# A change to a kernel

A Trainium2 kernel in raw Bass. Each change is traced through the code before it is run; then its result is given, and at the end why.

## The inputs

From the reference program:

~~~python
kernel_name = 'mk_macaron_d2_jaxref_r4_6ea76e'
~~~

The reference program's inputs, by name, type and shape:

~~~text
L0_attn_x: float32 [8, 1024, 256]
L0_attn_w_qkv: float32 [256, 768]
L0_attn_w_out: float32 [256, 256]
L0_attn_b_out: float32 [256]
L0_ffn_Wr: float32 [256, 8]
L0_ffn_br: float32 [8]
L0_ffn_W_up: float32 [4, 256, 682]
L0_ffn_b_up: float32 [4, 682]
L0_ffn_W_down: float32 [8, 682, 256]
L0_ffn_b_down: float32 [8, 256]
L1_attn_ln_gamma: float32 [256]
L1_attn_ln_beta: float32 [256]
L1_attn_in_proj_w: float32 [1024, 256]
L1_attn_conv_w: float32 [512, 1, 4]
L1_attn_conv_b: float32 [512]
L1_attn_x_proj_w: float32 [96, 512]
L1_attn_dt_proj_w: float32 [512, 64]
L1_attn_dt_proj_b: float32 [512]
L1_attn_A_log: float32 [512, 16]
L1_attn_D: float32 [512]
L1_attn_out_proj_w: float32 [256, 512]
L1_ffn_W_r: float32 [256, 256]
L1_ffn_W_k: float32 [256, 256]
L1_ffn_W_v: float32 [256, 256]
L1_ffn_mu_r: float32 [256]
L1_ffn_mu_k: float32 [256]
~~~

## The kernel

This version passes the check below. Parts that the changes do not touch are left out, as marked.

~~~python
import concourse.bass as bass
from concourse import mybir
from contextlib import ExitStack
fp32 = mybir.dt.float32
bf16 = mybir.dt.bfloat16
i32 = mybir.dt.int32
ACT = mybir.ActivationFunctionType
ALU = mybir.AluOpType
AX = mybir.AxisListType
P = 128
B, L, D = 8, 1024, 256
N_TOK = B * L
# ... lines 13 to 15 left out
BANK = 512
# ... lines 17 to 23 left out
def hold(eng, sem, value, passed):
    eng.wait_ge(sem, value)
    eng.sem_inc(passed, 1)
class Link:
    def __init__(self, eng, sem):
        self.eng, self.sem, self.base, self.n = eng, sem, 0, 0
    def at(self, base):
        self.base, self.n = base, 0
# ... lines 32 to 35 left out
    def wait(self):
        self.eng.wait_ge(self.sem, self.base + self.n)
# ... lines 38 to 48 left out
    def sb(self, name, shape, dt=fp32):
        return self.ctx.enter_context(self.nc.sbuf_tensor(f"{self.stage}_{name}", shape, dt))
    def ps(self, name, shape, dt=fp32):
        return self.ctx.enter_context(self.nc.psum_tensor(f"{self.stage}_{name}", shape, dt))
    def sem(self, name):
        self.all_sems.append(self.nc.alloc_semaphore(f"{self.stage}_{name}"))
        return self.all_sems[-1]
# ... lines 56 to 59 left out
def norm_stats(dve, link, x, stats, mv, stats_ready, passed):
    for t in range(LT):
        link.inc(dve.bn_stats(stats[:, t, :], x[:, t, :]))
    hold(dve, link.sem, link.base + link.n, passed)
    for t in range(LT):
        ins = dve.bn_aggr(mv[:, t, :], stats[:, t, :])
# ... lines 66 to 71 left out
        ins = dve.tensor_scalar(xn[:, t, :], x[:, t, :], mv[:, t, 0:1], rstd[:, t:t + 1],
                                ALU.subtract, ALU.mult)
# ... lines 74 to 90 left out
def moe_router(nc, tag, x_in, x_out, xn_dram, Wr, br, consts, logit):
    with ExitStack() as ctx:
# ... lines 93 to 106 left out
        consts_loaded = a.sem("consts_loaded")
# ... lines 108 to 112 left out
        d_step, g_step, passed = a.sem("d_step"), a.sem("g_step"), a.sem("passed")
        with nc.Block() as block:
            @block.sync
            def _(sp):
                for dst, src in ((ident[:, :], consts["ident"]),
                                 (wr[:, :, :], Wr.rearrange("(h p) e -> p h e", p=P)),
                                 (brb[:, :], br.rearrange("(o e) -> o e", o=1).to_broadcast([P, E]))):
                    sp.dma_start(dst, src).then_inc(consts_loaded, 16)
# ... lines 121 to 152 left out
            def _(pe):
                pe.wait_ge(consts_loaded, 16 * 3)
# ... lines 155 to 167 left out
            def _(dve):
                link = Link(dve, d_step)
                dve.wait_ge(consts_loaded, 16 * 3)
# ... lines 171 to 185 left out
def moe_choose(nc, tag, xn_dram, st_dram, consts, logit, slots):
    with ExitStack() as ctx:
# ... lines 188 to 196 left out
        S = a.sb("S", [P, E, TILES])
# ... lines 198 to 223 left out
        consts_loaded = a.sem("consts_loaded")
# ... lines 225 to 232 left out
        with nc.Block() as block:
            @block.sync
            def _(sp):
                for dst, src in ((ident[:, :], consts["ident"]), (same16[:, :], consts["same16"]),
                                 (below16[:, :], consts["below16"]), (pcol[:, :], consts["pcol"]),
                                 (trow[:, :], consts["trow"])):
                    sp.dma_start(dst, src).then_inc(consts_loaded, 16)
# ... lines 240 to 253 left out
            def _(pe):
                pe.wait_ge(consts_loaded, 16 * 5)
# ... lines 256 to 279 left out
            def _(dve):
                link = Link(dve, d_step)
                dve.wait_ge(consts_loaded, 16 * 5)
# ... lines 283 to 342 left out
def moe_ffn(nc, tag, x_out, xn_dram, Wup, bup, Wdown, bdown, consts, slots):
    HALF, HT = 512, 4
    IT = 2 * GS
    with ExitStack() as ctx:
# ... lines 347 to 368 left out
        gate_ready, bu_ready, passed = a.sem("gate_ready"), a.sem("bu_ready"), a.sem("passed")
        with nc.Block() as block:
            @block.sync
            def _(sp):
                sp.dma_start(ident[:, :], consts["ident"]).then_inc(ident_loaded, 16)
                sp.dma_start(bu_all[:, :, :].rearrange("p g f -> p (g f)"), bup).then_inc(bu_loaded, 16)
                with sp.Fori(0, NG) as i:
                    sp.wait_ge(up_ready, i * IT * FT)
                    sp.dma_start(wup[:, :, :], Wup.rearrange("g (h p) f -> g p h f", p=P)[i]).then_inc(wup_loaded, 16)
                    for x in range(GS):
                        sp.wait_ge(down_ready, (i * IT + 2 * x) * 2)
                        for dst, src in ((wdn[:, 0:FT - 1, :], Wdown[:, 0:(FT - 1) * P, :].rearrange("e (j p) d -> e p j d", p=P)),
                                         (wdn[0:FR, FT - 1, :], Wdown[:, (FT - 1) * P:F, :]),
                                         (wdn[FR:FR + 1, FT - 1, :], bdown.rearrange("e (o d) -> e o d", o=1))):
                            sp.dma_start(dst, src[GS * i + x]).then_inc(wdn_loaded, 16)
            @block.gpsimd
            def _(pool):
                pool.memset(mid[0][:, FT - 1, :], 1.0).then_inc(ones_ready, 1)
                pool.memset(mid[1][:, FT - 1, :], 1.0).then_inc(ones_ready, 1)
                def gather(i, m, first):
                    n, x, u = i * IT + m, m // 2, m % 2
                    if m % 2 == 0:
                        if not first or x:
# ... lines 392 to 394 left out
                        hold(pool, idx_ready, GS * i + x + 1, passed)
                    if not first or m >= 2:
                        pool.wait_ge(psT_ready, DH * (n - 1))
                        hold(pool, gate_ready, n - 1, passed)
# ... lines 399 to 403 left out
                def add(n, m):
                    x, u = m // 2, m % 2
                    pool.wait_ge(y_ready, 2 * n + 2)
                    for j in range(HT):
                        k = HT * (m % 2) + j
                        hold(pool, y_added, 16 * (HT * n + j), passed)
# ... lines 410 to 412 left out
                def group(i, first=False):
                    for m in range(IT):
                        gather(i, m, first)
                        if not first or m >= 2:
                            add(i * IT + m - 2, (m - 2) % IT)
                group(0, first=True)
# ... lines 419 to 424 left out
            def _(act):
                act.wait_ge(ones_ready, 2)
                act.wait_ge(bu_loaded, 16)
                def group(i, first=False):
# ... lines 429 to 431 left out
                    for m in range(IT):
                        n, u = i * IT + m, m % 2
                        if not first or m >= 2:
# ... lines 435 to 440 left out
                group(0, first=True)
# ... lines 442 to 444 left out
            def _(dve):
# ... lines 446 to 452 left out
                def scale(n, m):
                    u = m % 2
                    dve.wait_ge(gate_ready, n + 1)
                    if isinstance(n, int) and n < 2:
# ... lines 457 to 465 left out
                def group(i, first=False, last=False):
                    for m in range(IT):
                        if not (last and m == IT - 1):
                            take(i + (m + 1) // IT, (m + 1) % IT)
                        if not first or m:
                            scale(i * IT + m - 1, (m - 1) % IT)
                take(0, 0)
                group(0, first=True)
                with dve.Fori(1, NG - 1) as i:
                    group(i)
                group(NG - 1, last=True)
                scale(NG * IT - 1, IT - 1)
            @block.tensor
            def _(pe):
                def turn(i, m):
                    n, u = i * IT + m, m % 2
                    pe.wait_ge(g_loaded[u], 16 * HT * (2 * i + m // 2 + 1))
                    for h in range(DH):
                        pe.wait_ge(gT_ready, DH * n if isinstance(n, int) and not n else DH * (n - 1) + h + 1)
# ... lines 485 to 487 left out
                def up(i, m):
# ... lines 489 to 491 left out
                    for f in range(FT):
                        r = P if f < FT - 1 else FR
                        if not (isinstance(n, int) and n == 0 and f < 3):
# ... lines 495 to 499 left out
                def down(i, m):
# ... lines 501 to 503 left out
                    for k in range(2):
                        pe.wait_ge(y_ready, 0 if isinstance(n, int) and not n else 2 * (n - 1) + k + 1)
# ... lines 506 to 512 left out
                def group(i, first=False, last=False):
                    for m in range(IT):
                        up(i, m)
                        if not (last and m == IT - 1):
                            turn(i + (m + 1) // IT, (m + 1) % IT)
                        if not first or m:
# ... lines 519 to 521 left out
                group(0, first=True)
                with pe.Fori(1, NG - 1) as i:
                    group(i)
                group(NG - 1, last=True)
                down(NG - 1, IT - 1)
NH, HD = 16, 16
GH = 4
GROUPS = B * NH // GH
HG = NH // GH
AUG = 2 * HD
PARTS = 3
QREP = (3, 2, 1)
SK = 6 * HD
def qkv(nc, tag, x_in, qs, ks, vs, Wqkv, consts):
    with ExitStack() as ctx:
# ... lines 537 to 549 left out
        va = [a.sb(f"va{u}", [P, HG, LT, GH, AUG]) for u in range(2)]
# ... lines 551 to 553 left out
        consts_loaded = a.sem("consts_loaded")
# ... lines 555 to 560 left out
        d_step, g_step, passed = a.sem("d_step"), a.sem("g_step"), a.sem("passed")
        QP = 2 * DH * 2
        with nc.Block() as block:
            @block.sync
            def _(sp):
                sp.dma_start(ident[:, :], consts["ident"]).then_inc(consts_loaded, 16)
                sp.dma_start(w[:, :, :], Wqkv.rearrange("(h p) e -> p h e", p=P)).then_inc(consts_loaded, 16)
                with sp.Fori(0, B // 2) as i:
                    for u in range(2):
                        sp.wait_ge(xn_ready, 2 * i)
                        sp.dma_start(xt[u][:, :, :], rows(x_in, 2 * i + u)).then_inc(x_loaded[u], 16)
                        for c in range(QP):
                            n = (2 * i + u) * QP + c
                            sp.wait_ge(part3, n + 1)
                            src = (qs, ks)[c // 4].rearrange("b k (h p) t -> b h k p t", p=P)
                            for k in range(PARTS):
                                dst = src[2 * i + u][(c // 2) % 2][k]
                                sp.dma_start(dst[:, (c % 2) * BANK:(c % 2 + 1) * BANK],
                                             part[c % 4][k][:, :]).then_inc(part_stored[c % 4], 16)
                        sp.wait_ge(v_copied, (2 * i + u) * 4 + 4)
                        sp.dma_start(vs.rearrange("b g p r -> b p g r")[2 * i + u],
# ... lines 582 to 607 left out
            def _(pool):
# ... lines 609 to 612 left out
                with pool.Fori(0, B // 2) as i:
                    for u in range(2):
                        b = 2 * i + u
                        link.at(b + 3)
                        hold(pool, stats_ready, b + 1, passed)
# ... lines 618 to 623 left out
            def _(pe):
                pe.wait_ge(consts_loaded, 32)
# ... lines 626 to 648 left out
            def _(dve):
                link = Link(dve, d_step)
                dve.wait_ge(g_step, 3)
                with dve.Fori(0, B // 2) as i:
                    for u in range(2):
# ... lines 654 to 656 left out
                        norm_stats(dve, link, xt[u], stats[u], mv[u], stats_ready, passed)
# ... lines 658 to 664 left out
                            dve.tensor_tensor(rest[c % 4][:, :], psQ[c % 4][:, :], part[c % 4][0][:, :],
                                              ALU.subtract).then_inc(rest1, 1)
                        dve.wait_ge(v_stored[u], 16 * i)
                        for c in range(LT // 2):
                            dve.wait_ge(v_ready, 4 * b + c + 1)
                            for g in range(HG):
                                ins = dve.tensor_copy(
# ... lines 672 to 684 stand in the diff
        NW = 8
        wt = [a.sb(f"wt{k}", [P, BANK]) for k in range(NW)]
        mx = a.sb("mx", [P, GH * LT])
        mrest = a.sb("mrest", [P, GH * LT])
# ... lines 689 to 694 stand in the diff
        psE = [a.ps(f"psE{k}", [P, BANK]) for k in range(2)]
        psO = a.ps("psO", [P, L])
        consts_loaded, ones_ready = a.sem("consts_loaded"), a.sem("ones_ready")
        loaded = a.sems("loaded", HG)
        m_ready, m_used = a.sem("m_ready"), a.sem("m_used")
# ... lines 700 to 705 stand in the diff
        NU = len(UNITS)
        NE = NU * GH
        TILES_M = [(x, j) for j in reversed(range(LT)) for x in range(GH)]
        total_e, total_m = sum(q1 - q0 for _, q0, q1 in UNITS), sum(j + 1 for _, j in TILES_M)
        plan, done, k = [], 0, 0
# ... lines 711 to 725 stand in the diff
                for h in range(1, HG + 1):
# ... lines 727 to 740 stand in the diff
                    row = 0
                    for p, rep in enumerate(QREP):
                        for r in range(rep):
                            for dst, src, which in ((qst, qs, p), (kst, ks, r)):
                                v = src[:, which, heads, :].rearrange("b (x d) t -> b d x t", d=HD)[b]
                                sp.dma_start(dst[hg][row:row + HD, :, :], v).then_inc(loaded[hg], 16)
                            row += HD
                    sp.dma_start(va[hg][:, :, :, :].rearrange("p t h a -> p (t h a)"), vs[:, hg][b]).then_inc(loaded[hg], 16)
                def maxima(g, hg):
                    sp.wait_ge(m_used, base(g))
                    n = GH * LT
                    for p in range(PARTS):
                        sp.dma_start(qst[hg][SK + p:SK + p + 1, :, :].rearrange("o x (j t) -> o (x j) t", t=P),
                                     mT[p * n:(p + 1) * n, :]).then_inc(m_loaded, 16)
                def store(g, b, hg):
                    u = hg % 2
                    hold(sp, on_ready, g + 1, passed)
                    for x in range(GH):
                        sp.dma_start(oT[b][(hg * GH + x) * HD:(hg * GH + x + 1) * HD, :],
                                     on[u][AUG * x:AUG * x + HD, :]).then_inc(o_stored[u], 16)
                def step(g, b, hg, first=False, last=False):
                    if not isinstance(g, int) or g + HG - 1 < GROUPS:
                        if not first:
                            hold(sp, w_used, NU * g, passed)
                        load(b + (hg + HG - 1) // HG, (hg + HG - 1) % HG)
                    if not last:
                        maxima(g + 1, (hg + 1) % HG)
                    if not first:
                        store(g - 1, b if hg else b - 1, (hg - 1) % HG)
                for hg in range(HG - 1):
                    load(0, hg)
                maxima(0, 0)
                all_steps(sp, step)
                store(GROUPS - 1, B - 1, HG - 1)
                for u in range(2):
                    sp.wait_ge(o_stored[u], 16 * GH * GROUPS // 2)
            @block.gpsimd
            def _(pool):
                for u in range(HG):
# ... lines 780 to 786 stand in the diff
                    for hg in range(HG):
                        output(HG * b + hg, b, hg)
                for hg in range(HG):
                    output(HG * (B - 1) + hg, B - 1, hg)
            @block.scalar
            def _(act):
                def copy_o(g, hg):
                    act.wait_ge(w_used, NU * (g + 1))
                    act.wait_ge(on_ready, g if hg == 0 else g - 1)
                    act.copy(oS[hg % 2][:, :], psO[:, :]).then_inc(o_copied, 1)
                def step(g, b, hg, first=False, last=False):
                    for n, (kt, q0, q1) in enumerate(UNITS):
                        k = NU * g + n
                        if not first or n >= 2:
                            act.wait_ge(w_used, k - 1)
                        for x in range(GH):
                            act.wait_ge(e_ready, k * GH + x + 1)
                            act.activation(wt[(n * GH + x) % NW][:, 0:q1 - q0], psE[x % 2][:, 0:q1 - q0], ACT.Exp,
                                           scale=HD ** -0.5).then_inc(w_ready, 1)
                        if n == 0 and not first:
                            copy_o(g - 1, (hg - 1) % HG)
                all_steps(act, step)
                copy_o(GROUPS - 1, HG - 1)
            @block.vector
            def _(dve):
                link = Link(dve, d_step)
                def maximum(start, parity, n, k):
                    x, j = TILES_M[k]
                    dve.wait_ge(m_ready, start + n + 1)
                    dve.tensor_reduce(mx[:, x * LT + j:x * LT + j + 1], psM[(parity + n) % 2][:, 0:(j + 1) * P],
                                      AX.X, ALU.max).then_inc(m_used, 1)
                def parts(start, parity, n, g):
                    link.at(3 * g)
                    dve.wait_ge(m_used, start + n)
                    link.step(dve.tensor_scalar(mp[:, 0, :], mx[:, :], -1.0, None, ALU.mult))
                    link.step(dve.scalar_tensor_tensor(mrest[:, :], mx[:, :], -1.0, mp[:, 0, :], ALU.mult, ALU.subtract))
                    link.step(dve.tensor_copy(mp[:, 1, :], mrest[:, :]))
                    dve.tensor_tensor(mp[:, 2, :], mrest[:, :], mp[:, 1, :], ALU.subtract).then_inc(mp_ready, 1)
# ... lines 825 to 850 stand in the diff
                    x, j = TILES_M[k]
                    ps = psM[(parity + n) % 2]
                    if not isinstance(start, int) or start + n >= 2:
                        pe.wait_ge(m_used, start + n - 1)
                    for c in range(0, (j + 1) * P, BANK):
                        r = min(BANK, (j + 1) * P - c)
                        diag = c + r == (j + 1) * P
                        ins = pe.matmul(ps[:, c:c + r], qst[hg][0:SK, x, j * P:(j + 1) * P], kst[hg][0:SK, x, c:c + r],
                                        start=True, stop=not diag)
                        if diag:
                            ins = pe.matmul(ps[:, c + r - P:c + r], identb[:, :], later_k[:, :], start=False, stop=True)
                    ins.then_inc(m_ready, 1)
                def parts(start, parity, n, g):
                    pe.wait_ge(mp_ready, g + 1)
# ... lines 865 to 877 stand in the diff
                        if not first or n or x >= 2:
                            pe.wait_ge(w_ready, (NU * g + n) * GH + x - 1)
                        diag = q0 == kt * P
                        ins = pe.matmul(psE[x % 2][:, 0:q1 - q0], kst[hg][0:SK + PARTS, x, kt * P:(kt + 1) * P],
                                        qst[hg][0:SK + PARTS, x, q0:q1], start=True, stop=not diag)
                        if diag:
                            ins = pe.matmul(psE[x % 2][:, 0:P], identb[:, :], later_q[:, :], start=False, stop=True)
                        ins.then_inc(e_ready, 1)
                def values(g, hg, n):
                    kt, q0, q1 = UNITS[n]
                    pe.wait_ge(w_ready, (NU * g + n + 1) * GH)
                    for x in range(GH):
                        ins = pe.matmul(psO[AUG * x:AUG * (x + 1), q0:q1], va[hg][:, kt, x, :],
                                        wt[(n * GH + x) % NW][:, 0:q1 - q0], start=(kt == 0),
# ... lines 892 to 898 stand in the diff
                    for n in range(NU):
# ... lines 900 to 917 stand in the diff
                    maximum(0, 0, k, k, 0)
# ... lines 919 to 925 stand in the diff
        w = a.sb("w", [P, DH, D])
        bb = a.sb("bb", [P, D])
        xt = [a.sb(f"xt{u}", [P, LT, D]) for u in range(2)]
        o = [a.sb(f"o{u}", [P, DH, L]) for u in range(2)]
        y = [a.sb(f"y{u}", [P, LT, D]) for u in range(2)]
        ps = [a.ps(f"ps{k}", [P, 2, D]) for k in range(4)]
        consts_loaded = a.sem("consts_loaded")
        x_loaded, o_loaded, y_stored = a.sems("x_loaded"), a.sems("o_loaded"), a.sems("y_stored")
        ps_ready, xb_ready, y_ready = a.sem("ps_ready"), a.sem("xb_ready"), a.sem("y_ready")
        with nc.Block() as block:
            @block.sync
            def _(sp):
                sp.dma_start(w[:, :, :], Wout.rearrange("(h p) e -> p h e", p=P)).then_inc(consts_loaded, 16)
                sp.dma_start(bb[:, :], bout.rearrange("(o e) -> o e", o=1).to_broadcast([P, D])).then_inc(consts_loaded, 16)
                with sp.Fori(0, B // 2) as i:
                    for u in range(2):
                        sp.wait_ge(y_ready, 4 * 2 * i)
                        sp.dma_start(xt[u][:, :, :], rows(x_in, 2 * i + u)).then_inc(x_loaded[u], 16)
                        sp.dma_start(o[u][:, :, :], oT.rearrange("b (h p) t -> b p h t", p=P)[2 * i + u]).then_inc(o_loaded[u], 16)
# ... lines 945 to 953 left out
            def _(pool):
                pool.wait_ge(consts_loaded, 32)
                with pool.Fori(0, B // 2) as i:
                    for u in range(2):
                        pool.wait_ge(x_loaded[u], 16 * i + 16)
                        pool.wait_ge(y_stored[u], 16 * i)
                        pool.tensor_tensor(y[u][:, :, :], xt[u][:, :, :],
                                           bb[:, :].rearrange("p (o d) -> p o d", o=1).to_broadcast([P, LT, D]),
                                           ALU.add).then_inc(xb_ready, 1)
            @block.tensor
            def _(pe):
                pe.wait_ge(consts_loaded, 32)
# ... lines 966 to 985 left out
def channel_mix(nc, tag, x_in, x_out, WrT, WkT, WvT, mu, consts):
    with ExitStack() as ctx:
# ... lines 988 to 1000 left out
        before = a.sb("before", [P, 2, DH, L])
# ... lines 1002 to 1011 left out
        consts_loaded = a.sem("consts_loaded")
# ... lines 1013 to 1019 left out
        d_step, g_step, passed = a.sem("d_step"), a.sem("g_step"), a.sem("passed")
# ... lines 1021 to 1026 left out
        with nc.Block() as block:
            @block.sync
            def _(sp):
                for dst, src in ((ident[:, :], consts["ident"]), (mus[:, :, :].rearrange("p a h -> p (a h)"), mu),
                                 *((d_[:, :, :], s_.rearrange("(h p) d -> p h d", p=P))
                                   for d_, s_ in ((wr, WrT), (wk, WkT), (wv, WvT)))):
                    sp.dma_start(dst, src).then_inc(consts_loaded, 16)
                for u in range(2):
                    sp.dma_start(xt[u][:, :, :], rows(x_in, u)).then_inc(x_loaded[u], 16)
                with sp.Fori(1, B // 2) as i:
                    for u in range(2):
                        hold(sp, xo_ready, 4 * (2 * i + u - 1), passed)
                        sp.dma_start(xt[u][:, :, :], rows(x_in, 2 * i + u)).then_inc(x_loaded[u], 16)
            @block.gpsimd
            def _(pool):
# ... lines 1042 to 1044 left out
                def rstds(b):
                    link.at(b + 2)
                    hold(pool, stats_ready, b + 1, passed)
                    norm_rstd(pool, link, mv, veps, rstd, neg_half, EPS, rstd_ready)
                def step(b, u, i, last):
                    if not last:
# ... lines 1051 to 1065 left out
            def _(act):
# ... lines 1067 to 1080 left out
                def step(b, u, i, last):
# ... lines 1082 to 1089 left out
                    if not last:
# ... lines 1091 to 1098 left out
            def _(dve):
                link = Link(dve, d_step)
                dve.wait_ge(consts_loaded, 16 * 5)
                dve.tensor_scalar(omu[:, :, :], mus[:, :, :], -1.0, 1.0, ALU.mult, ALU.add).then_inc(omu_ready, 1)
                def normed(b, u, i):
                    link.at(b * LT)
                    dve.wait_ge(x_loaded[u], 16 * i + 16)
                    norm_stats(dve, link, xt[u], stats, mv, stats_ready, passed)
# ... lines 1107 to 1110 left out
                def mixed(b, u):
                    dve.wait_ge(r_ready, 0 if isinstance(b, int) and not b else 4 * b - 4)
# ... lines 1113 to 1117 left out
                def step(b, u, i, last):
                    if not last:
# ... lines 1120 to 1131 left out
            def _(pe):
                pe.wait_ge(consts_loaded, 16 * 5)
# ... lines 1134 to 1136 left out
                def by_row(c, ps, src, w, used, b, ready):
# ... lines 1138 to 1141 left out
                    for j in range(2):
                        t = 2 * c + j
                        for h in range(DH):
                            ins = pe.matmul(ps[c % 2][:, j * D:(j + 1) * D], src[:, h, t * P:(t + 1) * P],
                                            w[:, h, :], start=(h == 0), stop=(h == DH - 1))
                    ins.then_inc(ready, 1)
                def step(b, u, i, last):
# ... lines 1149 to 1158 left out
                    if not last:
# ... lines 1160 to 1174 left out
def mamba_inputs(nc, tag, x_in, x_res, stk, brep, crep, ucd, zsd, w, consts):
    with ExitStack() as ctx:
# ... lines 1177 to 1216 left out
        sems = {n: a.sem(n) for n in (
            "consts_loaded", "stats_ready", "rstd_ready", "xn_ready", "xm_ready", "stats2_ready", "rstd2_ready",
            "xr_ready", "xr_stored", "p_ready", "ub_ready", "c0_ready", "cv_ready", "uc_ready", "uc_stored",
            "xd_ready", "rep_ready", "ab_ready", "ex_ready", "ln_ready", "pos_ready", "dl_ready",
            "du_ready", "part1", "rest1", "part2", "part3", "d_step", "g_step", "passed", "a_step")}
        S = sems
# ... lines 1223 to 1229 left out
        with nc.Block() as block:
            @block.sync
            def _(sp):
                for dst, src in ((ident[:, :], consts["ident"]), (pick_b[:, :], consts["pick_b"]),
                                 (pick_c[:, :], consts["pick_c"]), (vec[:, :], w["vec"]),
# ... lines 1235 to 1237 left out
                    sp.dma_start(dst, src).then_inc(S["consts_loaded"], 16)
                for u in range(2):
                    sp.dma_start(xt[u][:, :, :], rows(x_in, u)).then_inc(x_loaded[u], 16)
                def step(b, i, u, more):
                    hold(sp, S["xr_ready"], b + 1, S["passed"])
# ... lines 1243 to 1245 left out
                    for j in range(IT_):
                        hold(sp, zs_ready, IT_ * b + j + 1, S["passed"])
                        sp.dma_start(zsd[b][j * P:(j + 1) * P, :], zs[j % 2][:, :]).then_inc(zs_stored[j % 2], 16)
                    hold(sp, S["uc_ready"], IT_ * (b + 1), S["passed"])
                    sp.dma_start(ucd.rearrange("b (j p) t -> b p j t", p=P)[b], uc[:, :, :]).then_inc(S["uc_stored"], 16)
                    for k, dst in enumerate((brep, crep)):
                        hold(sp, S["rep_ready"], 2 * b + k + 1, S["passed"])
                        sp.dma_start(dst[b], rep[k][:, :]).then_inc(rep_stored[k], 16)
                    for j in range(IT_):
                        for q in range(2):
                            hold(sp, S["part3"], 2 * (IT_ * b + j) + q + 1, S["passed"])
# ... lines 1257 to 1306 left out
            def _(act):
                act.wait_ge(S["consts_loaded"], 16 * 7)
# ... lines 1309 to 1359 left out
            def _(dve):
                link = Link(dve, S["d_step"])
                dve.wait_ge(S["consts_loaded"], 16 * 7)
                def norms(b, i, u):
                    link.at(b * 2 * LT)
                    dve.wait_ge(x_loaded[u], 16 * i + 16)
                    norm_stats(dve, link, xt[u], stats, mv, S["stats_ready"], S["passed"])
# ... lines 1367 to 1371 left out
                    norm_stats(dve, link, xn, stats, mv2, S["stats2_ready"], S["passed"])
# ... lines 1373 to 1416 left out
            def _(pe):
                pe.wait_ge(S["consts_loaded"], 16 * 7)
# ... lines 1419 to 1462 left out
def mamba_scan(nc, tag, stk, brep, crep, yd, w_alog, consts):
    with ExitStack() as ctx:
# ... lines 1465 to 1482 left out
        consts_loaded, psY_zeroed = a.sem("consts_loaded"), a.sem("psY_zeroed")
# ... lines 1484 to 1486 left out
        y_ready, ys_ready, passed = a.sem("y_ready"), a.sem("ys_ready"), a.sem("passed")
# ... lines 1488 to 1498 left out
        with nc.Block() as block:
            @block.sync
            def _(sp):
                sp.dma_start(spread[:, :, :].rearrange("k r p -> k (r p)"), consts["spread"]).then_inc(consts_loaded, 16)
                sp.dma_start(gather_d[:, :], consts["gather_d"]).then_inc(consts_loaded, 16)
                sp.dma_start(alog[:, :], w_alog).then_inc(consts_loaded, 16)
                def store(m, v):
                    hold(sp, ys_ready, m + 1, passed)
                    for r in range(SG):
                        sp.dma_start(yd[m][r], ys[v][32 * r:32 * r + GD, :]).then_inc(ys_stored[v], 16)
                with sp.Fori(0, B // 2) as i:
                    for u in range(2):
                        b = 2 * i + u
                        hold(sp, hc_ready, NGRP * 2 * i + HC, passed)
                        sp.dma_start(br[u][:, :], brep[b]).then_inc(bc_loaded[u], 16)
                        sp.dma_start(cr[u][:, :], crep[b]).then_inc(bc_loaded[u], 16)
                        with sp.Fori(0, NSTK // 2) as jj:
                            for v in range(2):
                                m = NSTK * b + 2 * jj + v
                                hold(sp, u_ready, SG * (m - 1) + U, passed)
# ... lines 1519 to 1527 left out
            def _(act):
                link = Link(act, a_step)
                act.sem_inc(dA_ready, D_A)
                for v in range(2):
                    act.sem_inc(ys_stored[v], 1)
                act.wait_ge(consts_loaded, 48)
# ... lines 1534 to 1553 left out
            def _(pe):
                pe.sem_inc(u_ready, U)
                pe.sem_inc(y_ready, Y)
                pe.wait_ge(consts_loaded, 48)
                pe.wait_ge(psY_zeroed, 1)
                def sums(m, v):
                    pe.wait_ge(hc_ready, SG * m + HC)
                    pe.wait_ge(ys_ready, m + 1)
                    for c in range(0, L, BANK):
                        for r in range(SG):
                            ins = pe.matmul(psY[32 * r:32 * r + GD, c:c + BANK], gather_d[:, :],
                                            hc[SG * v + r][:, c:c + BANK], start=True, stop=True)
                    ins.then_inc(y_ready, 1)
                def step(m, b, u, i, jj, v):
                    pe.wait_ge(st_loaded[v], 16 * PARTS * ((NSTK // 2) * b + jj + 1))
                    for r in range(SG):
# ... lines 1570 to 1578 left out
                        if r == 2:
                            sums(m, 1 - v)
                stacks(pe, step)
                sums(B * NSTK, 1)
            @block.vector
            def _(dve):
                dve.sem_inc(dB_ready, D_B)
                dve.sem_inc(hs_ready, HS)
# ... lines 1587 to 1609 left out
def mamba_output(nc, tag, x_res, x_out, yd, ucd, zsd, w_outT, d_vec):
    with ExitStack() as ctx:
# ... lines 1612 to 1620 left out
        consts_loaded = a.sem("consts_loaded")
        in_loaded, x_loaded, x_stored = a.sems("in_loaded"), a.sems("x_loaded"), a.sems("x_stored")
        skip_ready, gated_ready, ps_ready, x_ready = (a.sem(n) for n in ("skip_ready", "gated_ready", "ps_ready", "x_ready"))
        passed = a.sem("passed")
        with nc.Block() as block:
            @block.sync
            def _(sp):
                sp.dma_start(w[:, :, :], w_outT.rearrange("(h p) e -> p h e", p=P)).then_inc(consts_loaded, 16)
                sp.dma_start(dv[:, :], d_vec).then_inc(consts_loaded, 16)
                def load(b, u):
                    for dst, src in ((y, channels), (uc, ucd), (zs, zsd)):
                        sp.dma_start(dst[u][:, :, :], src.rearrange("b (j p) t -> b p j t", p=P)[b]).then_inc(in_loaded[u], 16)
# ... lines 1633 to 1635 left out
                with sp.Fori(1, B // 2) as i:
                    for u in range(2):
                        hold(sp, x_stored[u], 16 * i, passed)
                        load(2 * i + u, u)
            @block.scalar
            def _(act):
                with act.Fori(0, B // 2) as i:
                    for u in range(2):
                        hold(act, x_ready, 4 * (2 * i + u) + 4, passed)
# ... lines 1645 to 1655 left out
            def _(pe):
                pe.wait_ge(consts_loaded, 32)
# ... lines 1658 to 1670 left out
            def _(dve):
                dve.wait_ge(consts_loaded, 32)
# ... lines 1673 to 1677 left out
                def sums(b, i, u):
                    dve.wait_ge(x_loaded[u], 16 * i + 16)
                    for k in range(LT // 2):
                        dve.wait_ge(ps_ready, 4 * b + k + 1)
                        dve.tensor_tensor(xt[u][:, 2 * k:2 * k + 2, :], xt[u][:, 2 * k:2 * k + 2, :], ps[k][:, :, :],
                                          ALU.add).then_inc(x_ready, 1)
                skips(0, 0, 0)
                with dve.Fori(0, B // 2 - 1) as i:
                    for u in range(2):
                        skips(2 * i + u + 1, i + u, 1 - u)
                        sums(2 * i + u, i, u)
                skips(B - 1, B // 2 - 1, 1)
                sums(B - 2, B // 2 - 1, 0)
                sums(B - 1, B // 2 - 1, 1)
def constants():
    import numpy as np
    p, r = np.arange(P), np.arange(XR)
    same = (p[:, None] // 16 == p[None, :] // 16)
    col = np.arange(512)
    s, c = col // (E * 16), col % 16
    return {
        "ident": np.eye(P, dtype=np.float32),
        "same16": same.astype(np.float32),
        "below16": (same & (p[:, None] < p[None, :])).astype(np.float32),
# ... lines 1702 to 1708 stand in the diff
        "gather_d": (p[:, None] // NS == p[None, :GD]).astype(np.float32),
        "pcol": p[:, None].astype(np.float32),
        "trow": np.broadcast_to((4 * c + s).astype(np.dtype("bfloat16")), (P, 512)).copy(),
    }
def laid_out(inputs):
    import numpy as np
    w = {k: np.asarray(v) for k, v in inputs.items()}
# ... lines 1716 to 1719 left out
    bu = np.zeros((NG, FT * P), np.float32)
# ... lines 1721 to 1725 left out
    out["mu"] = np.stack([w["L1_ffn_mu_r"].reshape(DH, P), w["L1_ffn_mu_k"].reshape(DH, P)]).transpose(2, 0, 1).reshape(P, 2 * DH)
# ... lines 1727 to 1729 left out
    w_dt = np.zeros((XR, DI), np.float32)
# ... lines 1731 to 1735 left out
    out["vec"] = np.concatenate([tiles(m["ln_gamma"]), tiles(m["ln_beta"]), taps, tiles(m["conv_b"]), tiles(m["dt_proj_b"])], 1)
    out["d_vec"] = tiles(m["D"])
    out["alog"] = m["A_log"].reshape(NGRP, P).T
    return {k: np.ascontiguousarray(v) for k, v in out.items()}
def build(nc, x, out, w, c):
    def dram(name, shape, dt=fp32):
        return nc.dram_tensor(name, shape, dt).ap()
    x1, x2, x3, x4, x5, res = (dram(n, [N_TOK, D]) for n in ("x1", "x2", "x3", "x4", "x5", "res"))
    table = dram("table", [N_TOK, ROW])
# ... lines 1745 to 1751 stand in the diff
    yd = dram("yd", [B * NSTK + 2, SG, GD, L])
    experts = [w[n] for n in ("Wr", "br", "W_up", "b_up", "W_down", "b_down")]
# ... lines 1754 to 1760 stand in the diff
    mamba_inputs(nc, "s1", x4, res, stk, brep, crep, ucd, zsd, w, c)
    mamba_scan(nc, "s2", stk, brep, crep, yd, w["alog"], c)
    mamba_output(nc, "s3", res, x5, yd, ucd, zsd, w["w_mout"], w["d_vec"])
    channel_mix(nc, "c2", x5, out, *mixing, c)
def kernel(**inputs):
    import numpy as np
    import concourse.bacc as bacc
# ... lines 1768 to 1770 left out
    def given(name, a):
        arrays[name] = np.ascontiguousarray(a)
# ... lines 1773 to 1779 left out
~~~

## The check

Each version is built for the chip and then run in the instruction-level simulator with its race detector on. The run must end, and the outputs must be finite and agree with the reference within bounds. A version can fail by a data race, a semaphore race, a deadlock, NaN or inf, wrong values, a read of memory that it has not written, or a refusal by the build. The simulator fills memory that was never written with NaN and refuses most reads of bytes that still belong to an earlier tile. The race detector takes semaphore waits and drains, with what follows from them, as order. Queue order serves between TensorE's matmuls and transposes, except in the row-tile case below; on another engine it does not order a compute instruction's write after an earlier compute instruction's read, whatever the distance. It also counts as data races, when nothing orders them, two engines on one PSUM bank and 32-partition quadrant, reads included; two matmuls from different row tiles of one tiling mode into one bank and quadrant; and two Pool instructions in which different Q7 cores both read or both write the same 16 partitions, the cores being counted from each operand's start partition. A wait on an engine's compute instruction covers its earlier compute instructions. Most reads of SBUF or PSUM bytes last written under another tensor's name are refused, padding included.

## Change 1, to the kernel above

~~~diff
--- before.py
+++ after.py
@@ -672,13 +672,12 @@
                                     va[u][:, g, 2 * c:2 * c + 2, :, 0:HD],
                                     psV[c % 2][:, :].rearrange("p (j g h d) -> p g j h d", j=2, g=HG, d=HD)[:, g])
                             ins.then_inc(v_copied, 1)
-def attention(nc, tag, qs, ks, vs, oT, consts):
+def attention(nc, tag, qs, ks, vs, oT, inv_dram, consts):
     with ExitStack() as ctx:
         a = Pool_(nc, ctx, tag)
         identb = a.sb("identb", [P, P], bf16)
         later_k = a.sb("later_k", [P, P], bf16)
         later_q = a.sb("later_q", [P, P], bf16)
-        pick = a.sb("pick", [P, P])
         qst = [a.sb(f"qst{u}", [P, GH, L], bf16) for u in range(HG)]
         kst = [a.sb(f"kst{u}", [P, GH, L], bf16) for u in range(HG)]
         va = [a.sb(f"va{u}", [P, LT, GH, AUG]) for u in range(HG)]
@@ -689,6 +688,9 @@
         mp = a.sb("mp", [P, PARTS, GH * LT], bf16)
         mT = a.sb("mT", [PARTS * GH * LT, P], bf16)
         oS = [a.sb(f"oS{u}", [P, L]) for u in range(2)]
+        SB = GH * L // P
+        sums = a.sb("sums", [P, SB])
+        inv = a.sb("inv", [P, SB])
         rd = a.sb("rd", [P, L])
         on = [a.sb(f"on{u}", [P, L]) for u in range(2)]
         psM = [a.ps(f"psM{k}", [P, 2 * BANK]) for k in range(2)]
@@ -700,6 +702,7 @@
         mp_ready, m_loaded = a.sem("mp_ready"), a.sem("m_loaded")
         e_ready, w_ready, w_used = a.sem("e_ready"), a.sem("w_ready"), a.sem("w_used")
         o_copied = a.sem("o_copied")
+        sums_moved, inv_ready, inv_stored, rd_loaded = (a.sem(n) for n in ("sums_moved", "inv_ready", "inv_stored", "rd_loaded"))
         on_ready, o_stored = a.sem("on_ready"), a.sems("o_stored")
         d_step, passed = a.sem("d_step"), a.sem("passed")
         UNITS = [(kt, max(q, kt * P), q + BANK) for kt in range(LT) for q in range(0, L, BANK) if q + BANK > kt * P]
@@ -711,15 +714,14 @@
         for kt, q0, q1 in UNITS:
             done += q1 - q0
             n = []
-            while k < len(TILES_M) and sum(j + 1 for _, j in TILES_M[:k + 1]) <= 1.12 * total_m * done / total_e:
+            while k < len(TILES_M) and sum(j + 1 for _, j in TILES_M[:k + 1]) <= 1.4 * total_m * done / total_e:
                 n.append(k)
                 k += 1
             plan.append(n)
-        plan[-1] += list(range(k, len(TILES_M)))
         N_M = len(TILES_M)
-        SUM_AT = len(plan[0])
+        PARTS_AT = 1 + max(n for n in range(NU) if plan[n])
         def base(g):
-            return N_M + 1 if isinstance(g, int) and g == 0 else N_M + (N_M + 2) * g
+            return (N_M + 1) * (g + 1)
         def all_steps(eng, step):
             step(0, 0, 0, first=True)
             with eng.Fori(0, B - 1) as b:
@@ -727,14 +729,10 @@
                     step(HG * b + h, b + h // HG, h % HG)
             for h in range(1, HG):
                 step(HG * (B - 1) + h, B - 1, h, last=(h == HG - 1))
-        def sums_used(g):
-            if isinstance(g, int) and g >= GROUPS - 2:
-                return base(GROUPS - 1) + (g - (GROUPS - 2)) + 1
-            return N_M + (N_M + 2) * (g + 1) + SUM_AT + 1
         with nc.Block() as block:
             @block.sync
             def _(sp):
-                for dst, src in ((identb, "identb"), (later_k, "later_k"), (later_q, "later_q"), (pick, "pick")):
+                for dst, src in ((identb, "identb"), (later_k, "later_k"), (later_q, "later_q")):
                     sp.dma_start(dst[:, :], consts[src]).then_inc(consts_loaded, 16)
                 def load(b, hg):
                     heads = slice(hg * GH * HD, (hg + 1) * GH * HD)
@@ -780,7 +778,16 @@
                     pool.memset(kst[u][SK:SK + 32, :, :], 1.0).then_inc(ones_ready, 1)
                 def output(g, b, hg):
                     u = hg % 2
-                    pool.wait_ge(m_used, sums_used(g))
+                    hold(pool, o_copied, g + 1, passed)
+                    for x in range(GH):
+                        pool.dma_start(sums[AUG * x:AUG * (x + 1), :],
+                                       oS[u][AUG * x + HD:AUG * x + HD + 1, :].rearrange("o (q t) -> o q t", t=SB)).then_inc(sums_moved, 16)
+                    hold(pool, inv_ready, g + 1, passed)
+                    pool.dma_start(inv_dram.rearrange("x (q t) -> (x q) t", t=SB), inv[:, :]).then_inc(inv_stored, 16)
+                    hold(pool, inv_stored, 16 * (g + 1), passed)
+                    for x in range(GH):
+                        pool.dma_start(rd[AUG * x:AUG * (x + 1), :], inv_dram[x:x + 1, :].to_broadcast([AUG, L])).then_inc(rd_loaded, 16)
+                    pool.wait_ge(rd_loaded, 16 * GH * (g + 1))
                     pool.wait_ge(o_stored[u], 16 * GH * (2 * b + hg // 2))
                     pool.tensor_tensor(on[u][:, :], oS[u][:, :], rd[:, :], ALU.mult).then_inc(on_ready, 1)
                 with pool.Fori(0, B - 1) as b:
@@ -825,26 +832,24 @@
                     dve.wait_ge(m_ready, start + n + 1)
                     dve.wait_ge(m_loaded, 16 * PARTS * g)
                     dve.tensor_copy(mT[:, :], psM[(parity + n) % 2][0:PARTS * GH * LT, 0:P]).then_inc(m_used, 1)
-                def sums(start, parity, n, g):
-                    dve.wait_ge(m_ready, start + n + 1)
-                    dve.wait_ge(on_ready, g)
-                    dve.reciprocal(rd[:, :], psM[(parity + n) % 2][:, :]).then_inc(m_used, 1)
+                def reciprocals(g):
+                    dve.wait_ge(sums_moved, 16 * GH * (g + 1))
+                    dve.reciprocal(inv[:, :], sums[:, :]).then_inc(inv_ready, 1)
                 def step(g, b, hg, first=False, last=False):
-                    start, parity, n = base(g), int(first), 0
+                    start, parity, n = base(g), (hg + 1) % 2, 0
                     for u in range(NU):
-                        if u == 1 and not first:
-                            sums(start, parity, n, g - 1)
-                            n += 1
                         for k in [] if last else plan[u]:
                             maximum(start, parity, n, k)
                             n += 1
-                    if not last:
-                        parts(start, parity, n, g + 1)
+                        if u == PARTS_AT and not last:
+                            parts(start, parity, n, g + 1)
+                        if u == PARTS_AT and not first:
+                            reciprocals(g - 1)
                 for k in range(N_M):
                     maximum(0, 0, k, k)
                 parts(0, 0, N_M, 0)
                 all_steps(dve, step)
-                sums(base(GROUPS - 1), 0, 1, GROUPS - 1)
+                reciprocals(GROUPS - 1)
             @block.tensor
             def _(pe):
                 def maximum(start, parity, n, k, hg):
@@ -865,13 +870,6 @@
                     pe.wait_ge(m_used, start + n - 1)
                     pe.matmul(psM[(parity + n) % 2][0:PARTS * GH * LT, 0:P], mp[:, :, :].rearrange("p k n -> p (k n)"),
                               identb[:, :], start=True, stop=True).then_inc(m_ready, 1)
-                def sums(start, parity, n, g, hg):
-                    pe.wait_ge(o_copied, g + 1)
-                    pe.wait_ge(m_used, start + n - 1)
-                    for c in range(0, L, BANK):
-                        ins = pe.matmul(psM[(parity + n) % 2][:, c:c + BANK], pick[:, :], oS[hg % 2][:, c:c + BANK],
-                                        start=True, stop=True)
-                    ins.then_inc(m_ready, 1)
                 def scores(g, hg, n, first):
                     kt, q0, q1 = UNITS[n]
                     for x in range(GH):
@@ -892,7 +890,7 @@
                                         stop=(kt == q1 // P - 1))
                     ins.then_inc(w_used, 1)
                 def step(g, b, hg, first=False, last=False):
-                    start, parity, m = base(g), int(first), 0
+                    start, parity, m = base(g), (hg + 1) % 2, 0
                     pe.wait_ge(m_loaded, 16 * PARTS * (g + 1))
                     if not last:
                         pe.wait_ge(loaded[(hg + 1) % HG], LOADS * (b + (hg + 1) // HG + 1))
@@ -900,18 +898,15 @@
                         scores(g, hg, n, first)
                         if n == 0 and not first:
                             values(g - 1, (hg - 1) % HG, NU - 1)
-                        if n == 1 and not first:
-                            sums(start, parity, m, g - 1, (hg - 1) % HG)
-                            m += 1
                         if n:
                             values(g, hg, n - 1)
                         for k in [] if last else plan[n]:
                             maximum(start, parity, m, k, (hg + 1) % HG)
                             m += 1
-                    if not last:
-                        parts(start, parity, m, g + 1)
+                        if n == PARTS_AT and not last:
+                            parts(start, parity, m, g + 1)
                 LOADS = 16 * (2 * sum(QREP) + 1)
-                pe.wait_ge(consts_loaded, 16 * 4)
+                pe.wait_ge(consts_loaded, 16 * 3)
                 pe.wait_ge(ones_ready, HG)
                 pe.wait_ge(loaded[0], LOADS)
                 for k in range(N_M):
@@ -919,7 +914,6 @@
                 parts(0, 0, N_M, 0)
                 all_steps(pe, step)
                 values(GROUPS - 1, HG - 1, NU - 1)
-                sums(base(GROUPS - 1), 0, 1, GROUPS - 1, HG - 1)
 def project_out(nc, tag, x_in, x_out, oT, Wout, bout):
     with ExitStack() as ctx:
         a = Pool_(nc, ctx, tag)
@@ -1702,7 +1696,6 @@
         "identb": np.eye(P).astype(np.dtype("bfloat16")),
         "later_k": np.where(p[None, :] > p[:, None], -4e10, 0).astype(np.dtype("bfloat16")),
         "later_q": np.where(p[:, None] > p[None, :], -4e10, 0).astype(np.dtype("bfloat16")),
-        "pick": ((p[:, None] // AUG == p[None, :] // AUG) & (p[:, None] % AUG == HD)).astype(np.float32),
         "pick_b": (r[:, None] == DTR + p[None, :] % NS).astype(np.float32),
         "pick_c": (r[:, None] == DTR + NS + p[None, :] % NS).astype(np.float32),
         "spread": np.concatenate([(r[:, None] % SD == GD * k + p[None, :] // NS) for k in range(SG)], 1).astype(np.dtype("bfloat16")),
@@ -1745,7 +1738,7 @@
     scores = dram("scores", [P, 512])
     qs, ks = dram("qs", [B, PARTS, D, L], bf16), dram("ks", [B, PARTS, D, L], bf16)
     vs = dram("vs", [B, HG, P, LT * GH * AUG])
-    oT = dram("oT", [B, D, L])
+    oT, inv = dram("oT", [B, D, L]), dram("inv", [GH, L])
     stk = dram("stk", [B, PARTS, DI, 2, L], bf16)
     brep, crep = dram("brep", [B, P, L]), dram("crep", [B, P, L])
     ucd, zsd = (dram(n, [B, DI, L]) for n in ("ucd", "zsd"))
@@ -1754,7 +1747,7 @@
     mixing = [w[n] for n in ("W_r", "W_k", "W_v", "mu")]
     moe(nc, "m1", x, x1, table, scores, *experts, c)
     qkv(nc, "a1", x1, qs, ks, vs, w["w_qkv"], c)
-    attention(nc, "a2", qs, ks, vs, oT, c)
+    attention(nc, "a2", qs, ks, vs, oT, inv, c)
     project_out(nc, "a3", x1, x2, oT, w["w_out"], w["b_out"])
     moe(nc, "m2", x2, x3, table, scores, *experts, c)
     channel_mix(nc, "c1", x3, x4, *mixing, c)
~~~

### Trace

1. The hunks, in order.
- Signature gains `inv_dram`; `pick` removed.
- New SBUF `sums`, `inv` of [128, SB], SB = 4·1024/128 = 32.
- New semaphores `sums_moved`, `inv_ready`, `inv_stored`, `rd_loaded`.
- Plan factor 1.12 becomes 1.4; the `plan[-1] +=` line goes; `PARTS_AT` is new; `base(g)` = 33(g+1).
- `sums_used` removed; constant loads drop to three.
- Pool `output`: the `m_used` wait is replaced by three DMA stages: `oS` to `sums`, `inv` to `inv_dram`, `inv_dram` to `rd`.
- DVE: `sums` replaced by `reciprocals`; parity is `(hg + 1) % 2`; `parts` and `reciprocals` sit at `PARTS_AT`.
- PE: `sums` removed, same parity, `parts` at `PARTS_AT`, `consts_loaded` wait 48.
- Constant `pick` removed; DRAM `inv` [4, 1024] passed in.

2. Does the plan still cover all 32 maxima? With LT = 8 (L/P; its line is left out), UNITS widths are 512, 512, 384, 512, 256, 512, 128, 512, 512, 384, 256, 128, so NU = 12 and total_e = 4608. total_m = 4·36 = 144. The threshold is 0.04375·done: 22.4, 44.8, 61.6, 84, 95.2, 117.6, 123.2, 145.6. Cumulative tile costs are 8, 16, 24, 32, 39, 46, 53, 60, 66, 72, 78, 84, 89, 94, 99, …, 144. Unit 7 reaches 145.6, above 144, so all tiles are placed by unit 7. Rounding at the tie at 84 only moves one tile between units 3 and 4. PARTS_AT = 8, below 12, so `parts` is issued with n = 32.

3. Counts and parity. The prologue gives 32 maxima and one `parts`: 33 increments of `m_ready` and `m_used`, equal to `base(0)`. Each non-last step adds 33. Item index start + n selects `psM[(start+n) % 2]`; 33(g+1) has the parity of g+1, which equals (hg+1) % 2 since HG = 4. Step 0: start 33, parity 1, after the prologue's `parts` in `psM[0]`. Step 5: start 198, hg 1, parity 0. `pe.wait_ge(m_used, start + n - 1)` therefore covers the reader two items back, in the same buffer. Sync's `maxima(g)` waits for `base(g)`: 33 for g = 0, 1056 for g = 31, reached at the end of step 30's `parts`. `consts_loaded` gets 3·16 = 48. These agree.

4. The earlier `parts` against `mx`, `mp`, `mT`. DVE `parts` waits `m_used` ≥ start + 32 before reading `mx`; the next maxima follow the wait on `m_ready`, which depends on `mp_ready`. `mT` is rewritten after `dve.wait_ge(m_loaded, 16 * PARTS * g)`. The `maxima(g+1)` DMA writes rows of `qst[(hg+1)%4]` while PE scores read `qst[hg]`, a different tensor. Nothing opens here.

5. Removed PE `sums` took `pe.wait_ge(o_copied, g + 1)` with it. In the old step g it stood at n == 1, before `values(g, hg, 0)`, which writes `psO` with `start=(kt == 0)`. Is ACT's `act.copy(oS[..], psO[:, :])` for g−1 still ordered before that write? ACT order in step g: exps of unit 0, `copy_o(g-1)`, exps of unit 1. At n = 1 PE runs `scores` first, with `pe.wait_ge(w_ready, (NU * g + n) * GH + x - 1)`. For g = 1: NE = 48, and x = 3 waits for 52 + 2 = 54. Unit 0's exps take `w_ready` to 52; 53 and 54 come from unit 1's exps x = 0, 1, issued after the copy. A wait on an engine's compute instruction covers its earlier compute instructions, so the copy is complete before `values(1, .., 0)`. For g = 31 the wait is 1494 against 1492. The x = 2 wait already gives 53. The removed wait was redundant.

6. `oS[u]` rewrite. `copy_o(g)` waits `on_ready` ≥ g−1 or g, so the multiply of g−2 is done. That multiply follows `rd_loaded`, `inv_stored`, `inv_ready` and `sums_moved` of g−2, so the new DMA reads of `oS[u]` have finished too.

7. `sums`. The DMAs follow `hold(pool, o_copied, g + 1, passed)`. Source: partition 32x + 16 of `oS[u]`, viewed [1, 32, 32], later steps inside the row; destination 32 partitions × 32. This matches the Trainium skill, DMA: Bandwidth & Descriptors, which says an SBUF-side pattern takes its partition from dim 0 alone. All 128 partitions are written before the reciprocal, which waits 64(g+1): 64, then 128, finally 2048. Could later DMAs fill that count? Those of g+1 are issued after `hold(pool, inv_ready, g + 1, passed)`, which follows the DVE wait, and that same hold orders the rewrite of `sums` after the read.

8. `inv` and `inv_dram`. Reciprocal g+1 overwrites `inv`; it waits for `sums_moved` of g+1, whose DMAs were issued after `hold(pool, inv_stored, 16 * (g + 1), passed)`, so the store has read `inv`. The DMA page requires a completion wait between a DMA write and a DMA read of the same bytes; that hold supplies it. The next store into `inv_dram` is issued behind `pool.wait_ge(rd_loaded, 16 * GH * (g + 1))`, with two holds between. Layout: row (x q), column t is element 32q + t of head x, matching `sums[32x + q, t]`. The broadcast repeats the source only, which that page allows. Row 32x + 16 is the row `pick` selected, so values agree.

9. `rd`. The suspicion: DMAs of group g write `rd` while Pool's `tensor_tensor` of g−1 still reads it; the old `dve.wait_ge(on_ready, g)` is gone, and Pool's queue order does not count. Candidate chains: `o_copied` ≥ g+1 follows `act.wait_ge(on_ready, g if hg == 0 else g - 1)`. For hg = 0 (g = 4, 8, …) this needs multiply g−1 and closes. For g = 1 it waits `on_ready` ≥ 0; for g = 2, ≥ 1, the multiply of group 0 only.

10. Is there an indirect chain for hg ≠ 0? Copy g needs `w_used` ≥ 12(g+1), from `values(g, 11)` in PE step g+1, which opens with `m_loaded` ≥ 48(g+2) and `loaded`. Sync issues `maxima(g+1)` in step g, before `store(g-1)` with `hold(sp, on_ready, g, ..)`; earlier it held only `store(g-2)`, `on_ready` ≥ g−1. The load PE waits for is group g+2, issued in sync step g−1, earlier still. `inv_ready` g+1 comes from DVE step g+1 after `parts(g+2)`: its `m_loaded` ≥ 48(g+2) is the same DMA set, and its `m_ready` comes from PE step g+1. `pool.wait_ge(o_stored[u], ..)` stands after the `rd` DMAs. For g = 1: `rd` DMAs follow `maxima(2)` in sync step 1, which precedes the hold on `on_ready` ≥ 1. The `sem_inc(passed, 1)` in `hold` has no printed waiter and is no drain. The writes of `rd` for group 1 are unordered against multiply 0's read.

11. Deadlock? Reciprocal g−1 in DVE step g needs copy g−1, which needs PE step g unit 0 and multiply g−2 or g−3, fed by earlier DVE steps. Sync's hold in step g needs reciprocal g−1, after `parts(g+1)`, needing only `maxima(g)`. No cycle. SBUF growth is negative: 256 B added, 512 B freed.

12. Weighing. Counts, layouts and the `psO` order close. The missing order between `pool.tensor_tensor(on[u], oS[u], rd, ..)` and the next group's `pool.dma_start(rd[...])` exists on every schedule and first arises at g = 1. The forecast is a data race on `rd`.

Verdict before the run: it fails with a data race (chance of passing: 10 in 100).

### Result

The version failed with a data race.

~~~text
RaceCondition: Single-core race (core 0)
WRITE(a2_rd) without proper synchronization with prior op READ(a2_rd) which is Pool instruction #260, but this WRITE is only synchronized with Pool instructions through #250. The current op is SDMA packets on SWDGE queue 0 (qPoolDynamic) engines 0,1,2,3,4,5,6,7,8,9,10,11,12,13,14,15 (#142 on engine 0).
Prior Instruction I-4688 :  PL TensorTensor wait:S[a2_o_stored0]>=R[Pool_tmp_4685] out=[dt.float32@a2_on0_set:[[1024, 128], [1, 1024]]] in=[dt.float32@a2_oS0_set:[[1024, 128], [1, 1024]], dt.float32@a2_rd_set:[[1024, 128], [1, 1024]]] op=AluOpType.mult  update:S[a2_on_ready]++1
Current Instruction I-4704 :  PL DMACopy out=[dt.float32@a2_rd_set:[[1024, 32], [1, 1024]]] in=[dt.float32@inv_set:[[0, 32], [1, 1024]]] queue=qPoolDynamic mode=Copy oob_is_err=True cce_op=AluOpType.bypass single_packet=False ant_dge_precooked=False  update:S[a2_rd_loaded]+=16
~~~

## Trying a fix

Steps 9 and 10 found this. The message pairs multiply I-4688 (Pool #260, reading `a2_rd` beside `oS0`) with `rd` DMA I-4704, synchronized only through #250. The repair makes each group's `rd` DMAs wait for the preceding multiply's `on_ready`.

~~~diff
--- before.py
+++ after.py
@@ -786,4 +786,5 @@
                     pool.dma_start(inv_dram.rearrange("x (q t) -> (x q) t", t=SB), inv[:, :]).then_inc(inv_stored, 16)
                     hold(pool, inv_stored, 16 * (g + 1), passed)
+                    hold(pool, on_ready, g, passed)
                     for x in range(GH):
                         pool.dma_start(rd[AUG * x:AUG * (x + 1), :], inv_dram[x:x + 1, :].to_broadcast([AUG, L])).then_inc(rd_loaded, 16)
~~~

Group g's `rd` DMAs now follow `on_ready` ≥ g, thus the multiply of g−1; for g = 0 the wait is met at once. That multiply stands earlier in Pool's own queue and needs nothing issued later, so no cycle arises. Later `on_ready` increments come from Pool behind the wait, and `passed` has no printed waiter. The remaining risk is a second fault in the DMA chain or the moved `parts`, whose counts closed in the trace. Chance of passing: 88 in 100.

The patched version passed the check.

The run confirms that waiting on multiply g−1 removes the reported race and that no second fault shows in the simulator; the patched version was not run on a chip. The hold cures the fault. It excludes the overlap of group g's `rd` broadcasts with that multiply, which was the fault itself, and is redundant for hg = 0. Making ACT's wait in `copy_o` `on_ready` ≥ g for every hg would also close it, but would make the copies wait as well; this was not run.

## Why change 1 failed

The check's rule decides: off TensorE, queue order does not order a write after a compute instruction's earlier read. Before the change, `dve.wait_ge(on_ready, g)` protected `rd`.

Whether the order is missing on a chip too is open: the Trainium skill, GPSIMD Engine Reference, says a Q7 core starts the next Pool instruction while others may still run the previous one. Five DMA completions, in two stages, lie between, so actual corruption is uncertain; not run.

The trace in hindsight. The outcome came from the right cause. Steps 9 and 10 decided it and hold: the wait in `copy_o` closes the gap for hg = 0 alone, and no chain through Sync, PE or DVE closes it otherwise. Step 2 took LT = 8 from a left-out line. The message fits the g = 1 pair but does not print g. The patched version keeps the `psO`, `sums`, `inv` and `inv_dram` code closed in steps 5, 7 and 8, and the run shows no fault there in the simulator. Its added hold stands behind group g's `sums` DMAs and its store into `inv_dram`, but also orders those of later groups, so the run does not test steps 7 and 8 alone.

To carry over. When a change moves the writer of a reused buffer that a compute instruction reads to another engine or to a DMA, list the waits that left with the old writer and find, for every loop index, an order from the last such reader's completion to the new write: semaphore waits and drains, with what follows from them. Issuing a DMA from the reader's own queue does not by itself order its write after a compute instruction's read.
